# A change to a kernel

A Trainium2 kernel in raw Bass. Each change is traced through the code before it is run; then its result is given, and at the end why.

## The inputs

From the reference program:

~~~python
kernel_name = 'mk_sandwich_d2_jaxref_r8_7b5e5b'
~~~

The reference program's inputs, by name, type and shape:

~~~text
L0_attn_x: float32 [8, 256, 128]
L0_attn_w_qkv: float32 [384, 128]
L0_attn_w_out: float32 [128, 128]
L0_attn_b_out: float32 [128]
L0_attn_norm_g: float32 [1, 16, 1, 1]
L0_attn_norm_b: float32 [1, 16, 1, 1]
L0_ffn_Wqkv: float32 [6, 128, 3072]
L0_ffn_q_scale: float32 [6, 64]
L0_ffn_k_scale: float32 [6, 64]
L0_ffn_Wo: float32 [6, 1024, 128]
L0_ffn_ln_g: float32 [6, 128]
L0_ffn_ln_b: float32 [6, 128]
L0_ffn_W1: float32 [6, 128, 682]
L0_ffn_b1: float32 [6, 682]
L0_ffn_W2: float32 [6, 341, 128]
L0_ffn_b2: float32 [6, 128]
L1_attn_Wq: float32 [128, 128]
L1_attn_Wk: float32 [128, 128]
L1_attn_Wv: float32 [128, 128]
L1_attn_Wo: float32 [128, 128]
L1_attn_rel_emb: float32 [32, 16]
L1_ffn_gate_w: float32 [128, 8]
L1_ffn_gate_b: float32 [8]
L1_ffn_w1: float32 [8, 128, 512]
L1_ffn_b1: float32 [8, 512]
L1_ffn_w2: float32 [8, 512, 128]
L1_ffn_b2: float32 [8, 128]
~~~

## The kernel

This version passes the check below. Parts that the changes do not touch are left out, as marked.

~~~python
from contextlib import ExitStack
import concourse.bass as bass
from concourse import mybir
from concourse.alu_op_type import AluOpType as ALU
ACT = mybir.ActivationFunctionType
F32 = mybir.dt.float32
BF16 = mybir.dt.bfloat16
AX = mybir.AxisListType.X
P = 128
B, S, DIM, H = 8, 256, 128, 16
TOK = B * S
DEPTH = 6
ITEMS = DEPTH * B
DH = 64
PAIRS = H // 2
WIN = 32
NW = S // WIN
FF = int(DIM * 4 * 2 / 3)
FFR = FF - 2 * P
HD = DIM // H
# ... lines 21 to 42 left out
JOBS = [job for y in range(4)
        for job in ((0, range(y, H, 4)), (1, range(y, H // 2, 4)), (1, range(H // 2 + y, H, 4)))]
NJ = len(JOBS)
LAG = 4
GATE_OPS, TAIL_OPS = 13, 6
def wait(eng, s, value):
    if not isinstance(value, int) or value > 0:
        eng.wait_ge(s, value)
def build(nc, a, out):
    ctx = ExitStack()
    with ctx:
        def sb(name, shape, dt=F32):
            return ctx.enter_context(nc.sbuf_tensor(name, shape, dt))
        def sem(name):
            return ctx.enter_context(nc.semaphore(name))
        bank = [ctx.enter_context(nc.psum_tensor(f"bank{i}", [P, 512], F32)) for i in range(3)]
# ... lines 59 to 61 left out
        lnbank = ctx.enter_context(nc.psum_tensor("lnbank", [P, 512], F32))
        vbank = lnbank
# ... lines 64 to 67 left out
        ident, onesm, blk = const("ident"), const("onesm"), const("blk")
# ... lines 69 to 80 left out
        wqk = sb("wqk", [P, 2 * H * DH])
        wv = sb("wv", [P, H * DH])
# ... lines 83 to 94 left out
        n2 = sb("n2", [P, 2, H])
        rn = sb("rn", [P, 2, H])
        n2m = sb("n2m", [P, H])
# ... lines 98 to 107 left out
        ge = sb("ge", [P, 3, S])
        hT = sb("hT", [P, 3, S])
        vflat = vp[:, :, :, :].rearrange("p w q n -> p (w q n)")
        qTf = qT[:, :, :].rearrange("p a t -> p (a t)")
        aoTf = aoT[:, :, :].rearrange("p a t -> p (a t)")
# ... lines 113 to 120 left out
        bias = sb("bias", [P, H, S])
        sh = sb("sh", [P, 2, 512])
        px = sb("px", [P, 2, 512])
        pT = sb("pT", [P, 2, 512])
        ao = sb("ao", [P, 2, 512])
        biasf = bias[:, :, :].rearrange("p h t -> p (h t)")
        shf, pxf, pTf, aof = (t[:, :, :].rearrange("p a n -> p (a n)") for t in (sh, px, pT, ao))
        homes = ((biasf[:, 0:1024], biasf[:, 1024:2048], biasf[:, 2048:3072]),
                 (biasf[:, 3072:4096], qTf[:, 0:1024], qTf[:, 1024:2048]),
                 (shf, aoTf[:, 0:1024], aoTf[:, 1024:2048]),
# ... lines 131 to 138 left out
        bout = sb("bout", [P, 1])
        tabf = tab[:, :, :, :, :].rearrange("p l k r d -> p (l k r d)")
        mw2 = [f[:, 0:NE * EF // 2].rearrange("p (e c n) -> p e c n", e=NE // 2, c=4) for f in (kTf, tabf)]
        relv = sb("relv", [WIN, H])
# ... lines 143 to 160 stand in the diff
        mb1 = sb("mb1", [P, NE, 4])
        mb2 = sb("mb2", [P, NE, DIM])
        s4xn = (t1[:, 0, :], lnt[:, :])
        s4x = ao[:, 0, :]
        s4xt = (t1[:, 1, :], aoTf[:, 0:512])
# ... lines 166 to 169 left out
        cmp1, cmp2, cmp3 = (ge[:, i, :].rearrange("p (i n) -> p i n", i=4) for i in range(3))
        cmp4 = hT[:, 0, :].rearrange("p (i n) -> p i n", i=4)
# ... lines 172 to 180 left out
        yn = px[:, 0, :]
        outs = px[:, 1, :]
        ld_tables = sem("ld_tables")
        ld_const, ld_x, ld_s1, ld_vec = sem("ld_const"), sem("ld_x"), sem("ld_s1"), sem("ld_vec")
        ld_qk = [[sem(f"ld_{n}{half}") for half in range(2)] for n in "qk"]
        ld_v = sem("ld_v")
        ld_o, ld_w1, ld_w2 = sem("ld_o"), sem("ld_w1"), sem("ld_w2")
        ld_s3, ld_s4, ld_gate = sem("ld_s3"), sem("ld_s4"), sem("ld_gate")
# ... lines 189 to 191 left out
        cleared, tab_done, masks_cast = sem("cleared"), sem("tab_done"), sem("masks_cast")
        ln_mean, ln_d, ln_sq, ln_var, ln_eps, ln_rstd, ln_wide, ln_done = (
            sem("ln_" + n) for n in ("mean", "d", "sq", "var", "eps", "rstd", "wide", "done"))
        s1 = {n: sem("s1_" + n) for n in ("wt", "wts", "xt", "x", "qkv", "sb", "kv", "sb2", "g", "bd", "u", "pr", "n2",
                                          "n2m", "nr", "rn", "qg", "o", "os", "y", "ys", "x1")}
        z_ready = sem("z_ready")
        xs_ready = sem("xs_ready")
        p_full, v_full, t_full = sem("p_full"), sem("v_full"), sem("t_full")
# ... lines 200 to 206 left out
        pt_full, pt_done = sem("pt_full"), sem("pt_done")
        ot_full, ot_done = sem("ot_full"), sem("ot_done")
        o_full, rd_done, ao_done = sem("o_full"), sem("rd_done"), sem("ao_done")
# ... lines 210 to 216 stand in the diff
        s1bank = bank + [obank[:, 0, :], obank[:, 1, :], lnbank]
        def group(stream, j):
            return stream[:, 2 * j:2 * j + 2, :].rearrange("p b t -> p (b t)")
        block = ctx.enter_context(nc.Block())
        @block.sync
        def _(sp):
# ... lines 223 to 227 left out
            for col, name in enumerate(("L0_attn_norm_g", "L0_attn_norm_b")):
                per_head = a[name].rearrange("o h c d -> h (o c d)")
                sp.dma_start(nrm[:, col:col + 1], bass.AP(per_head.tensor, 0, [[1, H], [0, HD], [1, 1]])).then_inc(ld_s1, 16)
# ... lines 231 to 236 left out
            def load_qk(l, kind, half):
                lo = kind * H * DH + half * 512
                sp.dma_start(wqk[:, lo:lo + 512], a["L0_ffn_Wqkv"][l, :, lo:lo + 512]).then_inc(ld_qk[kind][half], 16)
            def load_v(l):
                sp.dma_start(wv[:, :], a["L0_ffn_Wqkv"][l, :, 2 * H * DH:3 * H * DH]).then_inc(ld_v, 16)
# ... lines 242 to 248 left out
            for half in range(2):
                for kind in range(2):
                    load_qk(0, kind, half)
            load_v(0)
            sp.wait_ge(cleared, 1)
# ... lines 254 to 258 left out
            for half, t in ((0, b1a), (1, b1g)):
                for c in range(3):
                    n = P if c < 2 else FFR
                    lo = half * FF + c * P
                    sp.dma_start(t[0:n, c, :], a["L0_ffn_b1"][:, lo:lo + n].rearrange("l p -> p l"), allow_slow_non_contiguous=True).then_inc(ld_vec, 16)
            sp.wait_ge(s3["ub"], 1)
# ... lines 265 to 271 left out
            def load_xs(t, b, odd):
# ... lines 273 to 276 left out
                wait(sp, v_full, 4 * t - 4)
                sp.dma_start(xs[0:64, odd, WIN:KW], Z[0:64, b, :]).then_inc(xs_ready, 16)
                sp.dma_start(xs[64:P, odd, WIN + 1:KW], Z[64:P, b, 0:S - 1]).then_inc(xs_ready, 16)
            def spread_values(t, j, slot):
                w = 2 * j + 2 * slot
                for o in range(2):
                    rows = slice(64 * o + WIN * slot, 64 * o + WIN * slot + WIN)
                    sp.dma_start(vp[rows, w].rearrange("p q n -> p (q n)"),
                                 vp[rows, 2 * j + 1].rearrange("p q n -> p (q n)")).then_inc(v_even[w // 4], 16)
            def layer(l, first, last):
                for n in range(B):
# ... lines 288 to 313 left out
                    if n == B - 1 and not last:
                        sp.wait_ge(v_full, 4 * t + 4)
# ... lines 316 to 323 left out
            sp.dma_start(bias[:, :, :], bass.AP(relu_dram.ap().tensor, 0, [[1, P], [384, H], [1, S]])).then_inc(rel_in, 16)
            for l in range(1, DEPTH - 1):
                layer(l, False, False)
            layer(DEPTH - 1, False, True)
# ... lines 328 to 337 stand in the diff
            for e in range(NE):
                sp.dma_start(mw2[e // 4][:, e % 4], a["L1_ffn_w2"][e].rearrange("(c p) n -> p c n", p=P)).then_inc(ld_s4, 16)
            outv = out.rearrange("(g b) (i p) m -> g p (b i) m", b=2, p=P)
# ... lines 341 to 345 left out
        def _(pe):
            def ln_mean_pe(src, w, u, b=lnbank):
                wait(pe, ln_done, u)
                nc.tensor.matmul(b[:, 0:w], onesm, src, start=True, stop=True).then_inc(ln_mean, 1)
            def ln_var_pe(w, u, b=lnbank):
# ... lines 351 to 354 left out
            def ln_wide_pe(w, u, b=lnbank):
                pe.wait_ge(ln_rstd, u + 1)
                for i in range(w // P):
                    mm = nc.tensor.transpose(b[:, i * P:i * P + P], lnr[:, i:i + 1].broadcast_to([P, P]), ident)
# ... lines 359 to 361 left out
            for c in range(4):
                mm = nc.tensor.transpose(bank[1][:, c * P:c * P + P], w1raw[:, c, :], ident)
            mm.then_inc(s1["wt"], 1)
            nc.tensor.matmul(bank[2][0:H, 0:384], relv[:, :], const("onehot")[0:WIN, :], start=True, stop=True).then_inc(s3["u"], 1)
            pe.wait_ge(ld_x, 16)
            pe.wait_ge(s1["wts"], 1)
            pe.wait_ge(s3["ub"], 1)
            def mean1(src, b):
                nc.tensor.matmul(b[:, :], onesm, src, start=True, stop=True).then_inc(ln_mean, 1)
# ... lines 371 to 375 left out
            def wide1(j, n, b):
                pe.wait_ge(ln_rstd, unit1(j, n) + 1)
                for i in range(4):
                    mm = nc.tensor.transpose(b[:, i * P:i * P + P], s1lnr[:, j, i:i + 1].broadcast_to([P, P]), ident)
                mm.then_inc(ln_wide, 1)
            def visit1(j, k):
                one, two = s1bank[2 * j], s1bank[2 * j + 1]
                if k == 0:
                    for i in range(4):
                        mm = nc.tensor.transpose(one[:, i * P:i * P + P], xin[:, 4 * j + i, :], ident)
# ... lines 386 to 435 left out
                if k == 12:
                    pe.wait_ge(s1["ys"], j + 1)
# ... lines 438 to 451 left out
            def projection(t, s, odd):
                r, half, kind = s // 4, (s // 2) % 2, s % 2
                if s == 0:
                    pe.wait_ge(xs_ready, 32 * t + 32)
                if s < 4:
                    pe.wait_ge(ld_qk[kind][half], (t // B) * 16 + 16)
# ... lines 458 to 460 left out
                lo = kind * H * DH + half * 512
# ... lines 462 to 472 left out
            def values(i, w, odd):
# ... lines 474 to 480 left out
                mm.then_inc(v_full, 1)
            def scores(i, k):
# ... lines 483 to 485 left out
                for q in range(4):
                    for w in range(4):
                        lo = r * P + w * WIN
                        for o in range(2):
                            own = slice(64 * o, 64 * o + 64)
                            keys = kT[own, 4 * g + q, lo:lo + 2 * WIN].rearrange("p (s j) -> p s j", s=2)
                            mm = nc.tensor.matmul(sbank[WIN * w:WIN * w + WIN, o, q * DH:q * DH + DH],
                                                  qT[own, 4 * g + q, lo:lo + WIN],
                                                  keys if w % 2 else keys[:, ::-1, :], start=False, stop=True,
                                                  skip_group_check=True)
# ... lines 496 to 517 left out
            def turn_out(i, k):
                pe.wait_ge(ao_done, 4 * i + k + 1)
                for q in range(4):
                    mm = nc.tensor.transpose(obank[:, 1, q * P:q * P + P], ao[:, k % 2, q * P:q * P + P], ident)
# ... lines 522 to 531 left out
            def hidden(i, c):
# ... lines 533 to 538 left out
                for half in range(2):
                    mm = nc.tensor.matmul(bank[2][0:n, half * S:half * S + S], w1[:, half * FF + c * P:half * FF + c * P + n],
                                          lnt[:, S:2 * S], start=True, stop=True)
                mm.then_inc(hd_full, 1)
            def contract(i):
                pe.wait_ge(h_done, 3 * i + 3)
                pe.wait_ge(ld_w2, (i // B) * 32 + 32)
                for c in range(3):
                    mm = nc.tensor.matmul(bank[2][:, 0:S], w2[:, c, :], hT[:, c, :], start=(c == 0), stop=(c == 2))
                mm.then_inc(ct_full, 1)
            def step(t, odd, p0, p1, p2, p3=True):
                i, f = t - 1, t - 2
                for s in range(8):
                    if p0:
                        projection(t, s, odd)
# ... lines 554 to 573 left out
                    if s in (3, 5, 7) and p0:
                        values(t, s // 2 - 1, odd)
                    if s == 1 and p1:
                        values(i, 3, 1 - odd)
# ... lines 578 to 598 left out
            for t in range(4, ITEMS - 1, 2):
                step(t, 0, True, True, True)
                step(t + 1, 1, True, True, True)
            step(ITEMS, 0, False, True, True)
            step(ITEMS + 1, 1, False, False, True)
            def project3(b, k, u):
                wait(pe, s3["part"], 2 * b + k)
                if k == 0:
                    pe.wait_ge(ln_done, u + 2)
                if k < 2:
                    for n in range(2):
                        mm = nc.tensor.matmul(lnbank[:, n * S:n * S + S], s3w[:, (2 * k + n) * P:(2 * k + n) * P + P], s3xn,
                                              start=True, stop=True)
                else:
                    for n in range(2):
                        mm = nc.tensor.matmul(lnbank[:, n * P:n * P + P], s3xn[:, n * P:n * P + P], s3w[:, 4 * P:5 * P],
# ... lines 615 to 624 stand in the diff
                    wait(pe, s3["v"], b)
                    ln_mean_pe(Z[:, b, :], S, u)
                if slot in (1, 4):
                    ln_var_pe(S, u + slot // 4)
                if slot in (2, 5):
                    ln_wide_pe(S, u + slot // 5)
                if slot == 3:
                    pe.wait_ge(x2_ready, b + 1)
                    ln_mean_pe(X[:, b, :], S, u + 1)
                if slot in (6, 7, 8):
                    project3(b, slot - 6, u)
            def finish(b, slot, u):
                if slot == 8:
                    wait(pe, s3["part"], min(2 * b + 4, 2 * B))
                    pe.wait_ge(ln_done, u)
                    out3(b)
                if slot == 9:
                    pe.wait_ge(s3["ys"], b + 1)
                    wait(pe, s3["v"], min(b + 2, B))
                    ln_mean_pe(s3y, S, u)
                if slot == 10:
                    ln_var_pe(S, u)
                if slot == 11:
                    ln_wide_pe(S, u)
            def scores3(b, odd, y):
                if y == 0:
                    pe.wait_ge(s3["qk"], 2 * b + 2)
                    pe.wait_ge(s3["qm"], b + 1)
                wait(pe, s3["mx"], NJ * b + 3 * y)
                for r in range(2):
                    w = P * (r + 1)
                    for g in range(4):
                        rows = slice(WIN * g, WIN * g + WIN)
                        mm = nc.tensor.matmul(quad[:, g, P * r:P * r + w], qm[rows, odd, y, r * P:r * P + P],
                                              s3k[odd][rows, 0:w], start=True, stop=True)
                mm.then_inc(s3["full"], 1)
            def turn3(n):
                pe.wait_ge(s3["px"], n + 1)
                wait(pe, s3["pts"], n)
# ... lines 664 to 669 stand in the diff
                y = m // 3
# ... lines 671 to 694 stand in the diff
                for m in range(NJ if next_batch else NJ + 4):
# ... lines 696 to 701 stand in the diff
                        prepare(b + 1, m, u if batch_before else LN_S3 + 2)
# ... lines 703 to 718 stand in the diff
            scores3(0, 0, 0)
            step3(0, 0, True, False)
            for b in range(1, B - 2, 2):
                step3(b, 1, True, True)
# ... lines 723 to 753 left out
            for g in range(B // 2):
# ... lines 755 to 760 left out
                for i in range(4):
                    mm = nc.tensor.transpose(bank[1][:, i * P:i * P + P], s4x[:, i * P:i * P + P], ident)
# ... lines 763 to 771 left out
        def _(act):
# ... lines 773 to 777 left out
            nc.scalar.copy(w1t, bank[1][:, :]).then_inc(s1["wts"], 1)
# ... lines 779 to 782 left out
            def visit1(j, k):
                one, two = s1bank[2 * j], s1bank[2 * j + 1]
                if k == 0:
                    act.wait_ge(s1["xt"], j + 1)
                    nc.scalar.copy(group(X, j), one[:, :]).then_inc(s1["x"], 1)
                if k in NORMS1:
                    square1(j, NORMS1.index(k))
                if k == 4:
                    act.wait_ge(s1["qkv"], j + 1)
                    nc.scalar.copy(s1b[j], one[:, :])
                    nc.scalar.copy(s1kv[j][:, 0:2, :].rearrange("p i n -> p (i n)"), two[:, :]).then_inc(s1["sb"], 1)
                if k == 5:
                    act.wait_ge(s1["kv"], j + 1)
                    nc.scalar.copy(s1kv[j][:, 2:4, :].rearrange("p i n -> p (i n)"), one[:, :]).then_inc(s1["sb2"], 1)
# ... lines 797 to 805 left out
                if k == 11:
                    act.wait_ge(s1["y"], j + 1)
                    nc.scalar.activation(s1b[j], two[:, :], ACT.Identity, bias=bout[:, :]).then_inc(s1["ys"], 1)
# ... lines 809 to 814 left out
            def take_values(i, j):
                act.wait_ge(v_full, 4 * i + j + 1)
                if j < 3:
                    wait(act, o_full, 4 * i - 2 + j)
                nc.scalar.copy(vp[:, 2 * j + 1, :, 0:DH], vbank[:, :].rearrange("p (a d) -> p a d", d=DH)).then_inc(v_done, 1)
            def take_turned(i, c, s):
                r, half, kind = c // 4, (c // 2) % 2, c % 2
                act.wait_ge(t_full, 8 * i + c + 1)
                wait(act, sc_full, 4 * i + half - (3 if c in (0, 2) else 1))
                src = bank[(s + 1) % 2][:, :].rearrange("p (a n) -> p a n", a=4)
                pairs = slice(4 * half, 4 * half + 4)
                if kind == 0:
                    last = nc.scalar.copy(qT[:, pairs, r * P:r * P + P], src)
                else:
                    lo = WIN + r * P
                    last = nc.scalar.copy(kT[:, pairs, lo:lo + P], src)
                last.then_inc(t_done, 1)
            def exps(i, k):
                act.wait_ge(sh_done, 4 * i + k + 1)
                wait(act, pt_full, 4 * i + k - 1)
                nc.scalar.activation(px[:, k % 2, :], sh[:, k % 2, :], ACT.Exp).then_inc(px_done, 1)
            def take_probs(i, k):
                act.wait_ge(pt_full, 4 * i + k + 1)
                wait(act, o_full, 4 * i + k - 1)
                nc.scalar.copy(pT[:, k % 2, :], obank[:, 0, :]).then_inc(pt_done, 1)
            def take_out(i, k):
# ... lines 841 to 844 left out
                nc.scalar.copy(aoT[:, 4 * g:4 * g + 4, r * P:r * P + P],
                               obank[:, 1, :].rearrange("p (a n) -> p a n", a=4)).then_inc(ot_done, 1)
            def gelu(i, c):
                n = P if c < 2 else FFR
                act.wait_ge(hd_full, 3 * i + c + 1)
                nc.scalar.activation(ge[0:n, c, :], bank[2][0:n, S:2 * S], ACT.Gelu,
                                     bias=b1g[0:n, c, bass.ds(i // B, 1)]).then_inc(ge_done, 1)
            def step(t, odd, p0, p1, p2, p3=True):
                i, f = t - 1, t - 2
                for s in range(8):
# ... lines 855 to 868 left out
                    if s == 1 and p2:
                        act.wait_ge(z1_done, f + 1)
                        nc.scalar.copy(xf[0:64, :], Z[0:64, f % B, :])
                        nc.scalar.copy(xf[64:P, 1:S], Z[64:P, f % B, 0:S - 1]).then_inc(xf_ready, 1)
# ... lines 873 to 884 left out
            act.wait_ge(cleared, 1)
# ... lines 886 to 890 left out
            for t in range(4, ITEMS - 1, 2):
                step(t, 0, True, True, True)
                step(t + 1, 1, True, True, True)
            step(ITEMS, 0, False, True, True)
            step(ITEMS + 1, 1, False, False, True)
            def prepare(b, odd, slot, u):
                if slot in (0, 3):
                    ln_sq_act(S, u + slot // 3)
# ... lines 899 to 905 stand in the diff
                    act.wait_ge(s3["y"], b + 1)
                    nc.scalar.copy(s3y, lnbank[:, S:2 * S]).then_inc(s3["ys"], 1)
                if slot == 9:
                    ln_sq_act(S, u)
            def take_turned3(n):
                act.wait_ge(s3["ptf"], n + 1)
                wait(act, s3["pv"], n - 1)
                nc.scalar.copy(pT[:, n % 2, :], bank[2][:, :]).then_inc(s3["pts"], 1)
            def exps3(b, m):
                n = NJ * b + m
                r, heads = JOBS[m]
# ... lines 917 to 951 stand in the diff
            step3(0, 0, True, False)
            for b in range(1, B - 2, 2):
                step3(b, 1, True, True)
# ... lines 955 to 959 left out
            def token_sources(g):
                if g < B // 2:
                    wait(act, s4["xt"], g)
                    nc.scalar.copy(s4x, group(X, g)).then_inc(s4["xc"], 1)
# ... lines 964 to 969 left out
            for g in range(B // 2):
# ... lines 971 to 973 left out
                nc.scalar.copy(s4xt[g % 2], bank[1][:, :]).then_inc(s4["xts"], 1)
# ... lines 975 to 986 left out
        def _(dve):
            tt, red = nc.vector.tensor_tensor, nc.vector.tensor_reduce
            def ln_d_dve(src, w, u, b=lnbank):
                dve.wait_ge(ln_mean, u + 1)
                tt(lnd[:, 0:w], src, b[:, 0:w], ALU.subtract).then_inc(ln_d, 1)
            def ln_eps_dve(w, u, b=lnbank):
# ... lines 993 to 995 left out
            def ln_out_dve(dst, w, u, b=lnbank):
                dve.wait_ge(ln_wide, u + 1)
                tt(dst, lnd[:, 0:w], b[:, 0:w], ALU.mult).then_inc(ln_done, 1)
            nc.vector.memset(w2[:, 2, :], 0.0)
            nc.vector.memset(hT[:, 2, :], 0.0)
            nc.vector.memset(xs[:, :, :], 0.0)
            nc.vector.memset(xf[:, :], 0.0)
            nc.vector.memset(kT[:, :, :], 0.0).then_inc(cleared, 1)
# ... lines 1004 to 1009 left out
            tt(uh[:, :], bank[2][0:H, 0:384], const("neg")[0:H, :], ALU.add).then_inc(s3["ub"], 1)
            def centre1(src, j, n, b):
                dve.wait_ge(ln_mean, unit1(j, n) + 1)
                tt(s1c[j], src, b[:, :], ALU.subtract).then_inc(ln_d, 1)
# ... lines 1014 to 1017 left out
            def out1(dst, j, n, b):
                dve.wait_ge(ln_wide, unit1(j, n) + 1)
                tt(dst, s1c[j], b[:, :], ALU.mult).then_inc(ln_done, 1)
            def visit1(j, k):
# ... lines 1022 to 1029 left out
                if k == 6:
                    dve.wait_ge(s1["g"], j + 1)
                    tt(s1bd[j], two[:, :].rearrange("p (c n) -> p c n", c=4), blk.unsqueeze(1).broadcast_to([P, 4, P]), ALU.mult)
                    nc.vector.tensor_scalar(s1bv[:, j, :], one[:, 0:4].rearrange("p (b o) -> p b o", o=2)[:, :, 0], nrm[:, 1:2], None,
                                            ALU.mult).then_inc(s1["bd"], 1)
                if k == 7:
                    dve.wait_ge(s1["u"], j + 1)
                    tt(s1a[j], s1b[j], one[:, :], ALU.mult).then_inc(s1["pr"], 1)
# ... lines 1038 to 1040 left out
                if k == 9:
                    dve.wait_ge(s1["nr"], j + 1)
                    nc.vector.reciprocal(s1c[j], s1d[j]).then_inc(s1["rn"], 1)
                    dve.wait_ge(s1["rn"], j + 1)
                    tt(s1f[j], s1b[j], s1c[j], ALU.mult).then_inc(s1["qg"], 1)
# ... lines 1046 to 1087 left out
            def parts(t, c):
# ... lines 1089 to 1094 left out
                tt(qk[:, both, :].rearrange("p o (h d) -> p o h d", d=DH),
                   heads(bank[c % 2][:, :]).unsqueeze(1).broadcast_to([P, 2, PAIRS, DH]),
                   table.broadcast_to([P, 2, PAIRS, DH]), ALU.mult).then_inc(parts_done, 1)
            def norms(t, m):
                lo = square_of(2 * m)
                wait(dve, rn_done, 4 * t + m - 1)
                red(n2[:, m % 2, :], qk[:, lo:lo + 2, :].rearrange("p a (h d) -> p (a h) d", d=DH), AX, ALU.add).then_inc(n2_raw, 1)
            def by_pair(ap):
                return ap.rearrange("p (q o n) -> p o q n", o=2, n=DH)
            def shift_scores(i, k):
# ... lines 1105 to 1110 left out
                tt(by_pair(sh[:, k % 2, :]), sc, m.unsqueeze(3).broadcast_to([P, 2, 4, DH]), ALU.subtract).then_inc(sh_done, 1)
# ... lines 1112 to 1117 left out
            def divide_out(i, k):
# ... lines 1119 to 1122 left out
                nc.vector.reciprocal(r, o[:, :, :, DH]).then_inc(rd_done, 1)
                dve.wait_ge(rd_done, 4 * i + k + 1)
                wait(dve, ot_full, 4 * i + k - 1)
                tt(by_pair(ao[:, b, :]), o[:, :, :, 0:DH], r.unsqueeze(3).broadcast_to([P, 2, 4, DH]),
                   ALU.mult).then_inc(ao_done, 1)
# ... lines 1128 to 1131 left out
            def scale_norm(i):
# ... lines 1133 to 1135 left out
                nc.vector.tensor_scalar(lnt[:, S:2 * S], lnt[:, 0:S], lng[:, l], lnb[:, l], ALU.mult, ALU.add).then_inc(ffn_in, 1)
            def gate(i, c):
# ... lines 1138 to 1140 left out
                nc.vector.scalar_tensor_tensor(out=hT[0:n, c, :], in0=bank[2][0:n, 0:S], scalar=b1a[0:n, c, l],
                                               in1=ge[0:n, c, :], op0=ALU.add, op1=ALU.mult).then_inc(h_done, 1)
# ... lines 1143 to 1147 left out
            def step(t, odd, p0, p1, p2, p3=True):
# ... lines 1149 to 1183 left out
            for t in range(4, ITEMS - 1, 2):
                step(t, 0, True, True, True)
                step(t + 1, 1, True, True, True)
            step(ITEMS, 0, False, True, True)
            step(ITEMS + 1, 1, False, False, True)
            step(ITEMS + 2, 0, False, False, False)
            def prepare(b, odd, slot, u):
# ... lines 1191 to 1205 left out
                if slot in (6, 7):
                    n = slot - 6
                    dve.wait_ge(s3["proj"], 3 * b + n + 1)
                    tt(s3part[:, n, :], lnbank[:, :], const("rope")[:, 512 * n:512 * n + 512], ALU.mult).then_inc(s3["part"], 1)
                    dve.wait_ge(s3["part"], 2 * b + n + 1)
                    if n == 0:
                        wait(dve, s3["qm"], b)
                    tt((s3q, s3k[odd])[n], s3part[:, n, 0:S], s3part[:, n, S:2 * S], ALU.add).then_inc(s3["qk"], 1)
            def finish(b, slot, u):
                x = X[:, b, :]
                if slot == 9:
                    ln_d_dve(s3y, S, u)
# ... lines 1218 to 1223 left out
            def shift3(b, m):
                n = NJ * b + m
                r, heads = JOBS[m]
                w = P * (r + 1)
                dve.wait_ge(s3["full"], 4 * b + m // 3 + 1)
                wait(dve, s3["px"], n - 2)
                for x, h in enumerate(heads):
                    last = nc.vector.tensor_tensor_reduce(out=s3sh[n % 3][:, x * w:x * w + w], in0=quad[:, h // 4, P * r:P * r + w],
# ... lines 1232 to 1265 stand in the diff
            step3(0, 0, True, False)
            for b in range(1, B - 2, 2):
                step3(b, 1, True, True)
# ... lines 1269 to 1291 left out
            def by_expert(ap):
                return ap.unsqueeze(2).broadcast_to([P, 4, NE])
# ... lines 1294 to 1297 left out
            def by_token(ap):
                return ap.unsqueeze(2).broadcast_to([P, 4, DIM])
            def gate_logits(g):
                dve.wait_ge(s4["gate"], g + 1)
                link(tt(lg[:, :, :], bank[0][:, 0:4 * NE].rearrange("p (i e) -> p i e", i=4),
                        gb[:, :].unsqueeze(1).broadcast_to([P, 4, NE]), ALU.add))
                link(red(g1[:, :], lg[:, :, :], AX, ALU.max))
                link(tt(lh[:, :, :], lg[:, :, :], by_expert(g1[:, :]), ALU.subtract))
            def choose(g):
                dve.wait_ge(s4["ex"], g + 1)
                link(red(g1[:, :], pe_[:, :, :], AX, ALU.add))
                link(nc.vector.reciprocal(g2[:, :], g1[:, :]))
                link(tt(pr_[:, :, :], pe_[:, :, :], by_expert(g2[:, :]), ALU.mult))
                other = pr_[:, :, :].unsqueeze(2).broadcast_to([P, 4, NE, NE])
                own = pr_[:, :, :].unsqueeze(3).broadcast_to([P, 4, NE, NE])
                link(tt(square(cmp1[:, :, :]), other, own, ALU.is_ge))
                link(tt(square(cmp2[:, :, :]), other, own, ALU.is_gt))
                link(tt(cmp3[:, :, :], cmp1[:, :, :], const("lower").unsqueeze(1).broadcast_to([P, 4, NE * NE]), ALU.mult))
                link(tt(cmp4[:, :, :], cmp2[:, :, :], const("upper").unsqueeze(1).broadcast_to([P, 4, NE * NE]), ALU.mult))
# ... lines 1317 to 1319 left out
            def centre_out(g):
                dve.wait_ge(s4["acc"], (NE - 1) * g + NE - 1)
                link_tail(red(st[:, 0, :], tokens(acc[:, :]), AX, ALU.add))
                link_tail(nc.vector.tensor_scalar(st[:, 1, :], st[:, 0, :], 1.0 / DIM, None, ALU.mult))
                link_tail(tt(tokens(yc), tokens(acc[:, :]), by_token(st[:, 1, :]), ALU.subtract))
            def variance_out(g):
                dve.wait_ge(s4["ysq"], g + 1)
                link_tail(red(st[:, 2, :], tokens(ysq), AX, ALU.add))
                link_tail(nc.vector.tensor_scalar(st[:, 3, :], st[:, 2, :], 1.0 / DIM, 1e-5, ALU.mult, ALU.add))
            def result(g):
                dve.wait_ge(s4["rs"], g + 1)
                link_tail(tt(tokens(yn), tokens(yc), by_token(rs[:, :]), ALU.mult))
# ... lines 1332 to 1336 left out
            for g in range(B // 2):
# ... lines 1338 to 1345 left out
                for e in range(NE):
                    dve.wait_ge(s4["of"], NE * g + e + 1)
                    ob = (bank[4][:, :], obank[:, 0, :])[e % 2]
                    tt(tokens(ob2[:, e % 2, :]), tokens(ob), mb2[:, e, :].unsqueeze(1).broadcast_to([P, 4, DIM]), ALU.add)\
# ... lines 1350 to 1352 left out
                    tt(tokens(oms[:, e % 2, :]), tokens(ob2[:, e % 2, :]), msk[:, :, e:e + 1].broadcast_to([P, 4, DIM]), ALU.mult)\
# ... lines 1354 to 1359 left out
        def _(pool):
# ... lines 1361 to 1363 left out
            def rotate(t, m):
                pair = rot[:, 2 * m:2 * m + 2, :]
                lo = swapped_of(2 * m)
# ... lines 1367 to 1369 left out
                swapped = qk[:, lo:lo + 2, :].rearrange(halves, o=2, d=DH // 2)[:, :, ::-1, :]
# ... lines 1371 to 1378 left out
                tt(whole, whole, rn[:, m % 2, :].unsqueeze(2).broadcast_to([P, H, DH]), ALU.mult).then_inc(rot_done, 1)
# ... lines 1380 to 1385 left out
            def step(t, odd, p0, p1, p2, p3=True):
# ... lines 1387 to 1394 left out
            step(3, 1, True, True, True)
            for t in range(4, ITEMS - 1, 2):
                step(t, 0, True, True, True)
# ... lines 1398 to 1408 stand in the diff
                nc.gpsimd.tensor_scalar(dst[:, :, 0, :], src[:, :, 1, :], -1.0, None, ALU.mult)
                last = nc.gpsimd.tensor_copy(dst[:, :, 1, :], src[:, :, 0, :])
            last.then_inc(s3["w"], 1)
            def mask_q(b, odd):
                pool.wait_ge(s3["qk"], 2 * b + 1)
                wait(pool, s3["full"], 4 * b - 4)
                for r in range(2):
                    back = s3q.rearrange("p (r t) -> p r t", r=2)[:, r, ::-1]
                    last = tt(qm[:, odd, :, r * P:r * P + P], back.unsqueeze(1).broadcast_to([P, 4, P]),
                              const("headm").unsqueeze(2).broadcast_to([P, 4, P]), ALU.mult)
                last.then_inc(s3["qm"], 1)
            def step3(b, next_batch, batch_before):
                u = 3 * b + (LN_S3 + 1)
                if next_batch:
# ... lines 1423 to 1425 left out
                if batch_before:
                    inverse_deviations(S, u + 2 if next_batch else u)
# ... lines 1428 to 1451 left out
def constants():
# ... lines 1453 to 1456 left out
    c["ident"] = np.eye(P, dtype=f)
    c["onesm"] = np.full((P, P), 1.0 / DIM, f)
    head = np.arange(P) // HD
    c["blk"] = (head[:, None] == head[None, :]).astype(f)
    c["headm"] = (head[:, None] % 4 == np.arange(4)[None, :]).astype(f)
    half = np.arange(0, DH, 2, dtype=f)
    inv_freq = (f(1.0) / f(10000.0) ** (half / f(DH))).astype(f)
# ... lines 1464 to 1466 left out
    base = (half + f(0.4 * DH)) / f(1.4 * DH)
    power = (t - f(S // 2)) / f(WIN // 2)
# ... lines 1469 to 1475 left out
    inv_freq = (f(1.0) / f(10000.0) ** (np.arange(0, HD, 2, dtype=f) / f(HD))).astype(f)
    emb = t[:, None] * inv_freq[None, :]
    emb = np.tile(np.concatenate([emb, emb], -1), (1, H)).T
    cos, sin, down = np.cos(emb), np.sin(emb), f(1.0 / math.sqrt(HD))
# ... lines 1480 to 1491 left out
    c["ones"] = np.ones((P, WIN), f)
    c["mhalf"] = np.full((P, H), -0.5, f)
    packed = np.concatenate([c[n].astype(f) for n, _ in WIDTHS], 1)
    q, key = np.arange(WIN)[:, None], np.arange(2 * WIN)[None, :] - WIN
    hidden = np.where((key > q) | (key < q - WIN), -1e30, 0.0)
    def own_first(m):
        return np.concatenate([m[:, WIN:], m[:, :WIN]], 1)
    tile = np.tile(np.concatenate([own_first(hidden), hidden] * 2, 0), (1, PAIRS))
    first = tile.copy()
    first[0:WIN] = np.tile(own_first(np.where(key < 0, -1e30, hidden)), (1, PAIRS))
# ... lines 1502 to 1522 left out
~~~

## The check

Each version is built for the chip and then run in the instruction-level simulator with its race detector on. The run must end, and the outputs must be finite and agree with the reference within bounds. A version can fail by a data race, a semaphore race, a deadlock, NaN or inf, wrong values, a read of memory that it has not written, or a refusal by the build. The simulator fills memory that was never written with NaN and refuses most reads of bytes that still belong to an earlier tile.

## Change 1, to the kernel above

~~~diff
--- before.py
+++ after.py
@@ -143,18 +143,18 @@
         uh = sb("uh", [H, 384])
         relu_dram = nc.dram_tensor("rel_by_distance", [H, 384], F32)
         s3w = wqk[:, 0:5 * P]
-        s3wo = wv[:, 0:4 * P].rearrange("p (g n) -> p g n", g=4)
+        s3wo = wv[:, 0:P]
         s3xn = t1[:, 0, 0:S]
         s3part = qn
-        dn, rdn = (sb(n, [P, 2, 2, 2, 4]) for n in ("dn", "rdn"))
+        dn, rdn = (sb(n, [P, 2, 2 * H]) for n in ("dn", "rdn"))
+        rdw = sb("rdw", [P, 2, 2 * P])
         s3q, s3k = t1[:, 1, 0:S], (t1[:, 1, S:2 * S], t1[:, 0, S:2 * S])
         qm = rotf[:, 0:8 * S].rearrange("p (o y t) -> p o y t", o=2, y=4)
         vs = qTf[:, 0:4 * H * WIN].rearrange("p (o i h n) -> p o i h n", o=2, i=2, h=H)
-        s3ot = aoTf[:, 0:4 * S].rearrange("p (y t) -> p y t", y=4)
-        s3y = aoTf[:, 4 * S:5 * S]
+        s3ot, s3y = aoTf[:, 0:S], aoTf[:, S:2 * S]
         s3px = (px[:, 0, :], px[:, 1, :], ao[:, 0, :])
         s3sh = (sh[:, 0, :], sh[:, 1, :], ao[:, 1, :])
-        s3raw = [t.rearrange("p c t -> p (c t)")[:, 0:2 * S] for t in (ge[:, :, :], hT[:, :, :])]
+        s3raw = ge[:, 0, :]
         mw1 = vflat[:, 0:NE * EF].rearrange("p (e f) -> p e f", e=NE)
         gw = sb("gw", [P, NE])
         gb = sb("gb", [P, NE])
@@ -210,7 +210,7 @@
         z1_done, xf_ready, ffn_in = sem("z1_done"), sem("xf_ready"), sem("ffn_in")
         ge_done, h_done = sem("ge_done"), sem("h_done")
         s3 = {n: sem("s3_" + n) for n in ("w", "proj", "part", "qk", "qm", "v", "full", "mx", "px", "rdn", "raw",
-                                          "rdw", "ptf", "pts", "pv", "ot", "y", "ys", "u", "ub")}
+                                          "rdb", "rdw", "ptf", "pts", "pv", "ot", "y", "ys", "u", "ub")}
         x2_ready, x3_ready = sem("x2_ready"), sem("x3_ready")
         s4 = {n: sem("s4_" + n) for n in ("gate", "xc", "xt", "xts", "d", "ex", "hf", "relu", "of", "ofr", "om", "acc",
                                           "ysq", "t", "rs", "out")}
@@ -328,10 +328,8 @@
             sp.wait_ge(p_full, 8 * ITEMS)
             for k, name in ((0, "L1_attn_Wq"), (2, "L1_attn_Wk"), (4, "L1_attn_Wv")):
                 sp.dma_start(s3w[:, k * P:k * P + P], a[name]).then_inc(ld_s3, 16)
-            sp.wait_ge(cleared, 2)
-            src = a["L1_attn_Wo"].rearrange("(g y d) n -> g d y n", g=4, y=4)
-            for g in range(4):
-                sp.dma_start(s3wo[WIN * g:WIN * g + HD, :, :], src[g]).then_inc(ld_s3, 16)
+            sp.wait_ge(v_full, 4 * ITEMS)
+            sp.dma_start(s3wo, a["L1_attn_Wo"]).then_inc(ld_s3, 16)
             sp.wait_ge(o_full, 4 * ITEMS)
             sp.wait_ge(parts_done, 8 * ITEMS)
             sp.dma_start(mw1, a["L1_ffn_w1"].rearrange("e m f -> m e f")).then_inc(ld_s4, 16)
@@ -615,10 +613,8 @@
                                               start=True, stop=True)
                 mm.then_inc(s3["proj"], 1)
             def out3(b):
-                pe.wait_ge(s3["ot"], 2 * b + 2)
-                for g in range(4):
-                    mm = nc.tensor.matmul(lnbank[:, S:2 * S], s3wo[:, g, :], s3ot[:, g, :], start=(g == 0), stop=(g == 3))
-                mm.then_inc(s3["y"], 1)
+                pe.wait_ge(s3["ot"], b + 1)
+                nc.tensor.matmul(lnbank[:, S:2 * S], s3wo, s3ot, start=True, stop=True).then_inc(s3["y"], 1)
             def prepare(b, slot, u):
                 if slot == 0:
                     pe.wait_ge(z_ready, b + (ITEMS + 1))
@@ -664,6 +660,9 @@
                 for q in range(4):
                     mm = nc.tensor.transpose(bank[2][:, q * P:q * P + P], s3px[n % 3][:, q * P:q * P + P], ident)
                 mm.then_inc(s3["ptf"], 1)
+            def placed(odd, kb, h):
+                lo = WIN * h + WIN - HD - HD * (h % 4)
+                return vs[:, odd, kb, :, :].rearrange("p h n -> p (h n)")[:, lo:lo + WIN]
             def weigh3(n):
                 b, m = n // NJ, n % NJ
                 r, heads = JOBS[m]
@@ -671,24 +670,20 @@
                 pe.wait_ge(s3["pts"], n + 1)
                 if m == 0:
                     pe.wait_ge(s3["v"], b + 1)
-                if m in (0, 6):
-                    wait(pe, s3["ot"], 2 * b - 1 + m // 6)
-                lo = (y % 2) * S + r * P
+                    wait(pe, s3["ot"], b - 1)
+                lo = r * P
                 for kb in range(r + 1):
                     for x, h in enumerate(heads):
                         row, q = WIN * (h // 4), x * (r + 1) + kb
-                        mm = nc.tensor.matmul(bank[y // 2][row:row + WIN, lo:lo + P], vs[:, b % 2, kb, h, :],
-                                              pT[:, n % 2, q * P:q * P + P], start=(kb == 0), stop=(kb == r))
+                        mm = nc.tensor.matmul(bank[b % 2][row:row + WIN, lo:lo + P], placed(b % 2, kb, h),
+                                              pT[:, n % 2, q * P:q * P + P], start=(y == 0 and kb == 0), stop=(y == 3 and kb == r),
+                                              skip_group_check=True)
                 mm.then_inc(s3["pv"], 1)
-            def spread_inverses(b, half):
-                pe.wait_ge(s3["rdn"], 2 * b + half + 1)
-                pe.wait_ge(s3["raw"], 2 * b + half + 1)
-                for y in range(2):
-                    for r in range(2):
-                        lo = y * S + r * P
-                        for g in range(4):
-                            mm = nc.tensor.matmul(bank[half][WIN * g:WIN * g + WIN, lo:lo + P],
-                                                  rdn[:, half, y, r, g:g + 1].broadcast_to([P, WIN]), ident, start=True, stop=True)
+            def spread_inverses(b):
+                pe.wait_ge(s3["rdb"], b + 1)
+                pe.wait_ge(s3["raw"], b + 1)
+                for r in range(2):
+                    mm = nc.tensor.transpose(bank[b % 2][:, r * P:r * P + P], rdw[:, b % 2, r * P:r * P + P], ident)
                 mm.then_inc(s3["rdw"], 1)
             def step3(b, odd, next_batch, batch_before):
                 u = 3 * b + (LN_S3 + 1)
@@ -696,6 +691,10 @@
                     n = NJ * b + m
                     if 2 <= n <= NJ * B + 1:
                         turn3(n - 2)
+                    if m in (2, 5, 8):
+                        scores3(b, odd, m // 3 + 1)
+                    if m == NJ - 1 and next_batch:
+                        scores3(b + 1, 1 - odd, 0)
                     if 3 <= n <= NJ * B + 2:
                         weigh3(n - 3)
                     if next_batch:
@@ -703,16 +702,10 @@
                     if batch_before:
                         finish(b - 1, m, u + 2 if next_batch else u)
                     if m == 3 and batch_before:
-                        spread_inverses(b - 1, 1)
-                    if m == 9:
-                        spread_inverses(b, 0)
+                        spread_inverses(b - 1)
                     if m == 15:
-                        spread_inverses(b, 1)
-                    if m in (2, 5, 8):
-                        scores3(b, odd, m // 3 + 1)
-                    if m == NJ - 1 and next_batch:
-                        scores3(b + 1, 1 - odd, 0)
-            pe.wait_ge(ld_s3, 16 * 7)
+                        spread_inverses(b)
+            pe.wait_ge(ld_s3, 16 * 4)
             pe.wait_ge(s3["w"], 1)
             for slot in range(9):
                 prepare(0, slot, LN_S3)
@@ -899,7 +892,7 @@
                 if slot == 8:
                     act.wait_ge(s3["proj"], 3 * b + 3)
                     wait(act, s3["pv"], NJ * b - NJ)
-                    nc.scalar.copy(vs[:, odd, :, :, 0:HD], lnbank[:, 0:2 * P].rearrange("p (i h d) -> p i h d", i=2, h=H))\
+                    nc.scalar.copy(vs[:, odd, :, :, WIN - HD:WIN], lnbank[:, 0:2 * P].rearrange("p (i h d) -> p i h d", i=2, h=H))\
                         .then_inc(s3["v"], 1)
             def finish(b, slot, u):
                 if slot == 8:
@@ -917,35 +910,34 @@
                 w = P * (r + 1)
                 act.wait_ge(s3["mx"], n + 1)
                 wait(act, s3["ptf"], n - 2)
-                if m in (0, 6):
-                    wait(act, s3["rdn"], 2 * b - 1 + m // 6)
+                if m == 0:
+                    wait(act, s3["rdn"], b - 1)
                 for x, h in enumerate(heads):
-                    g = h // 4
                     last = nc.scalar.activation(s3px[n % 3][:, x * w:x * w + w], s3sh[n % 3][:, x * w:x * w + w], ACT.Exp,
                                                 bias=mx[:, n % 3, x:x + 1], scale=-1.0,
-                                                accum_out=dn[:, m // 6, (m // 3) % 2, r, g:g + 1])
+                                                accum_out=dn[:, b % 2, H * r + h:H * r + h + 1])
                 last.then_inc(s3["px"], 1)
-            def take_raw(b, half):
-                act.wait_ge(s3["pv"], NJ * b + 6 * half + 6)
-                wait(act, s3["ot"], 2 * b - 1 + half)
-                nc.scalar.copy(s3raw[half].rearrange("p (c t) -> p c t", c=4),
-                               bank[half][:, :].rearrange("p (c t) -> p c t", c=4)[:, :, ::-1]).then_inc(s3["raw"], 1)
+            def take_raw(b):
+                act.wait_ge(s3["pv"], NJ * b + NJ)
+                wait(act, s3["ot"], b)
+                nc.scalar.copy(s3raw.rearrange("p (r t) -> p r t", r=2),
+                               bank[b % 2][:, 0:S].rearrange("p (r t) -> p r t", r=2)[:, :, ::-1]).then_inc(s3["raw"], 1)
             def step3(b, odd, next_batch, batch_before):
                 u = 3 * b + (LN_S3 + 1)
                 for m in range(NJ if next_batch else NJ + 3):
                     n = NJ * b + m
+                    if m < NJ:
+                        exps3(b, m)
+                    if 2 <= n <= NJ * B + 1:
+                        take_turned3(n - 2)
                     if batch_before:
                         finish(b - 1, m, u + 2 if next_batch else u)
                     if next_batch:
                         prepare(b + 1, 1 - odd, m, u if batch_before else LN_S3 + 2)
-                    if m < NJ:
-                        exps3(b, m)
-                    if 2 <= n <= NJ * B + 1:
-                        take_turned3(n - 2)
                     if m == 2 and batch_before:
-                        take_raw(b - 1, 1)
-                    if m in (8, 14):
-                        take_raw(b, m // 14)
+                        take_raw(b - 1)
+                    if m == 14:
+                        take_raw(b)
             act.wait_ge(s3["w"], 1)
             for slot in range(9):
                 prepare(0, 0, slot, LN_S3)
@@ -1232,34 +1224,35 @@
                                                           in1=bias[:, h, S - w:S], scale=-1.0, scalar=3e38, op0=ALU.add,
                                                           op1=ALU.min, accum_out=mx[:, n % 3, x:x + 1])
                 last.then_inc(s3["mx"], 1)
-            def invert(b, half):
-                dve.wait_ge(s3["px"], NJ * b + 6 * half + 6)
-                wait(dve, s3["rdw"], 2 * b - 1 + half)
-                flat = [t[:, half].rearrange("p y r g -> p (y r g)") for t in (rdn, dn)]
-                nc.vector.reciprocal(flat[0], flat[1]).then_inc(s3["rdn"], 1)
-            def divide3(b, half):
-                dve.wait_ge(s3["rdw"], 2 * b + half + 1)
+            def invert(b):
+                dve.wait_ge(s3["px"], NJ * b + NJ)
+                nc.vector.reciprocal(rdn[:, b % 2, :], dn[:, b % 2, :]).then_inc(s3["rdn"], 1)
+                dve.wait_ge(s3["rdn"], b + 1)
+                wait(dve, s3["rdw"], b - 1)
+                nc.vector.tensor_copy(rdw[:, b % 2, :].rearrange("p (h d) -> p h d", d=HD),
+                                      rdn[:, b % 2, :].unsqueeze(2).broadcast_to([P, 2 * H, HD])).then_inc(s3["rdb"], 1)
+            def divide3(b):
+                dve.wait_ge(s3["rdw"], b + 1)
                 wait(dve, s3["y"], b)
-                tt(aoTf[:, 512 * half:512 * half + 512].rearrange("p (c t) -> p c t", c=4),
-                   s3raw[half].rearrange("p (c t) -> p c t", c=4),
-                   bank[half][:, :].rearrange("p (c t) -> p c t", c=4)[:, :, ::-1], ALU.mult).then_inc(s3["ot"], 1)
+                tt(s3ot.rearrange("p (r t) -> p r t", r=2), s3raw.rearrange("p (r t) -> p r t", r=2),
+                   bank[b % 2][:, 0:S].rearrange("p (r t) -> p r t", r=2)[:, :, ::-1], ALU.mult).then_inc(s3["ot"], 1)
             def step3(b, odd, next_batch, batch_before):
                 u = 3 * b + (LN_S3 + 1)
                 for m in range(NJ if next_batch else NJ + 4):
                     if m < NJ:
                         shift3(b, m)
                     if m == 2 and batch_before:
-                        invert(b - 1, 1)
-                    if m in (8, 14):
-                        invert(b, m // 14)
+                        invert(b - 1)
+                    if m == 14:
+                        invert(b)
                     if next_batch:
                         prepare(b + 1, 1 - odd, m, u if batch_before else LN_S3 + 2)
                     if batch_before:
                         finish(b - 1, m, u + 2 if next_batch else u)
                     if m == 3 and batch_before:
-                        divide3(b - 1, 1)
-                    if m in (9, 15):
-                        divide3(b, m // 15)
+                        divide3(b - 1)
+                    if m == 15:
+                        divide3(b)
             dve.wait_ge(rel_in, 16)
             for slot in range(9):
                 prepare(0, 0, slot, LN_S3)
@@ -1398,11 +1391,9 @@
                 step(t + 1, 1, True, True, True)
             step(ITEMS, 0, False, True, True)
             step(ITEMS + 1, 1, False, False, True)
-            pool.wait_ge(v_full, 4 * ITEMS)
-            nc.gpsimd.memset(wv[:, 0:4 * P], 0.0).then_inc(cleared, 1)
             pool.wait_ge(o_full, 4 * ITEMS)
             nc.gpsimd.memset(qTf[:, 0:4 * H * WIN], 0.0)
-            pool.wait_ge(ld_s3, 16 * 7)
+            pool.wait_ge(ld_s3, 16 * 4)
             for k in (0, 2):
                 src = s3w[:, k * P:k * P + P].rearrange("p (h o d) -> p h o d", o=2, d=HD // 2)
                 dst = s3w[:, k * P + P:k * P + 2 * P].rearrange("p (h o d) -> p h o d", o=2, d=HD // 2)
~~~

### Trace

1. Diff, hunk by hunk.
 - Declarations: `s3wo` becomes `wv[:, 0:P]`; `dn`, `rdn` become [P, 2, 32]; new `rdw` is [P, 2, 256]; `s3ot`, `s3y` become 256 columns each of `aoTf`; `s3raw` becomes `ge[:, 0, :]`. New semaphore `rdb`.
 - SP: one Wo load replaces four, after `v_full`; the `cleared` 2 wait goes.
 - PE: `out3` is one matmul; `placed` is a sliding window over `vs`; `weigh3` gathers all four y into `bank[b % 2]`, rows 32g, columns r*P; `spread_inverses` is two transposes per batch; `scores3` moves ahead of `weigh3`; `ld_s3` threshold becomes 64.
 - ACT: values go to columns 24:32 of each `vs` slot; `accum_out` column is 16r+h; `take_raw` runs once per batch; `exps3`/`take_turned3` move first.
 - DVE: `invert` adds a broadcast copy to `rdw`; `divide3` runs once per batch.
 - Pool: the `wv` memset goes; `ld_s3` becomes 64.

2. Loads. Do the counts agree? Three DMAs Wq, Wk, Wv plus one Wo give 4×16 = 64, which both PE and Pool await. The Wo load overwrites `wv` after `sp.wait_ge(v_full, 4 * ITEMS)`, so the last value projections have read it. The removed memset was needed only for padding rows; `s3wo` now has 128 real rows. Old source rows `(g y d)` equal 8h+d with h = 4g+y, the order now used. Any other reader of `cleared` at 2 would be in left-out lines; the printed waits use 1.

3. `placed`. lo = 32h + 24 − 8(h%4), length 32. For h=0: 24..56, head 0's values at offset 0, then head 1's columns 0..24. For h=3: 96..128, values at offset 24. For h=12: 408..440; h=15: 480..512, inside the 512 columns. The zeros come from `nc.gpsimd.memset(qTf[:, 0:4 * H * WIN], 0.0)`, 2048 columns = 2·2·16·32, and ACT's `prepare` writes only `WIN - HD:WIN`. So each matmul puts head h at rows 32g + 8y .. +8 and zeros on the other 24 rows of its quadrant. The packing therefore relies on real accumulation over y in each quadrant.

4. Does the accumulation hold? `start=(y == 0 and kb == 0)`. JOBS begins: m=0 (r=0, heads 0,4,8,12), m=1 (r=1, heads 0,4), m=2 (r=1, heads 8,12), m=3 (r=0, heads 1,5,9,13), and so on.
 - m=0, b=0: four matmuls with start on `bank[0]`, quadrants 0..3, columns 0:128. Bits set there.
 - m=1: kb=0, heads 0 and 4, start=True, quadrants 0 and 1, columns 128:256. The Trainium skill's PSUM page states that a starting matmul clears the written bits of the whole 2 KiB bank in the quadrants it writes, not just of its own columns. Columns 0:128 share that bank with 128:256 (`bank` tensors are [P, 512] F32, exactly 2 KiB). Their bits in quadrants 0 and 1 are cleared; the data stays. kb=1 then adds onto 128:256 correctly.
 - m=2: the same clears quadrants 2 and 3.
 - m=3: y=1, r=0, start=False, columns 0:128. Bits are clear, so the matmul overwrites. Head 1's window is zero on rows 0..8, so rows 0..8 of quadrant 0, head 0's output, become 0. Heads 4, 8 and 12 are lost likewise.
 - m=4, m=5: y=1, r=1, start=False, bits on 128:256 are still set: accumulation is right. m=6 and m=9 add to columns 0:128 correctly, since m=3 set the bits.

5. Could an ordering save it? PE writes land in issue order, and `weigh3(n)` is issued in increasing n, so m=1 always lies between m=0 and m=3. `skip_group_check=True` changes no flag. The old code was clear of this: each quadrant's group (kb 0, then kb 1) ended before another start in that quadrant. Every batch repeats the pattern: heads 0, 4, 8, 12 contribute zero for 128 of the 256 tokens.

6. Is the wrong value finite? `take_raw` copies zeros for those rows, `divide3` multiplies by finite inverses, and Wo sums them. The result is finite but lacks a quarter of the heads in half the tokens.

7. Inverses. `dn` column 16r+h is broadcast eightfold to column 128r + 8h + d; the transpose puts it on row 8h+d, matching the packing. All 32 columns of a batch are written: r=0 by four jobs of four heads, r=1 by eight jobs of two. `dn` reuse: `exps3` m=0 waits `rdn` ≥ b−1, batch b−2's inversion. `rdw` reuse waits `rdw` ≥ b−1, batch b−2's transposes. The read of `rdn` after its write waits `rdn` ≥ b+1. The transposes wait `rdb` ≥ b+1.

8. Bank reuse. `weigh3` at m=0 of b waits `ot` ≥ b−1, so `divide3(b−2)` has finished with `bank[b % 2]`. `spread_inverses` waits `raw` ≥ b+1 before overwriting. During step b, ACT and DVE read `bank[(b-1) % 2]` while PE weighs into the other. `s3raw` is single: `take_raw(b)` waits `ot` ≥ b. `s3ot` is single: `divide3(b)` waits `y` ≥ b, and `out3(b)` waits `ot` ≥ b+1. No unordered pair appears.

9. Deadlock? In step b+1, PE m=2 issues weigh of batch b's m=11, needing `pts` 12b+12 from ACT's m=1. ACT's `take_raw` follows at m=2 with `pv` 12b+12; PE m=3 then needs `raw` and `rdb`, both from m=2. DVE m=3 needs `rdw` from PE m=3. Moved `scores3` at m=2 needs `mx` 12b+3, from DVE `shift3` m=2, whose `px` threshold is 12b. The last batch: weigh of m=11 at PE m=14, `take_raw` and `invert` at 14, spread and divide at 15; PE and DVE run 16 slots, ACT 15. No cycle.

10. Space and operands: growth is 2048 + 256 bytes per partition, and the total cannot be formed from the printed lines. The matmul output rows start at 0/32/64/96, width 32, and the broadcast copy is SBUF to SBUF.

11. Weighing. Synchronisation, layout and counts hold in the printed lines. The start flag at m=1 and m=2 clears the bits of the r=0 columns on every schedule, so m=3 overwrites instead of adding. The forecast is finite but wrong outputs.

Verdict before the run: it gives wrong values (chance of passing: 7 in 100).

### Result

The version failed with a data race.

~~~text
PsumBankConflict: PSUM bank conflict (core 0): PE WRITE(lnbank) and the earlier Activation READ(lnbank) both use PSUM bank 7, partitions 0-31, and nothing orders them: the earlier instruction is Activation instruction #1955 and engine PE is only synchronized with Activation instructions through #1954.
Prior Instruction I-30549 : ACT TensorCopy wait:S[s3_pv]>=12 out=[dt.float32@qT_set+24:[[2048, 128], [32, 32], [1, 8]]] in=[dt.float32@lnbank_set:[[512, 128], [1, 256]]]  update:S[s3_v]++1
Current Instruction I-23086 :  PE Matmult wait:S[ln_done]>=66 out=[dt.float32@lnbank_set:[[512, 128], [1, 256]]] in=[dt.float32@aoT_set+256:[[2048, 128], [1, 256]], dt.float32@cst_set+128:[[2868, 128], [1, 128]]] start_tensor_calc=True stop_tensor_calc=True tile_size=(128, 128) tile_position=(0, 0)  update:S[ln_mean]++1
~~~

## Trying a fix

The PE line is the mean matmul of `finish(0, 9)`: it reads `s3y` and writes `lnbank` columns 0:256. The Activation line is the value copy of `prepare(2, ..., 8)`; its wait `s3_pv` >= 12 is `NJ * b - NJ` for b=2, and it makes the third `s3["v"]` increment. `finish` waits only for `min(b + 2, B)` = 2. The old order hid this: `weigh3` at PE m=9 waited for `pts` from `take_turned3` at ACT m=8, behind that copy. The change moved `take_turned3` ahead. The repair counts the copy itself, so batch b needs `min(b + 3, B)`; restoring the ACT order would undo an intended line. Separately, step 4 of the trace found that starts at m=1 and m=2 clear the bits of the r=0 columns; only m=0 may start, and it covers all four quadrants.

~~~diff
--- before.py
+++ after.py
@@ -637,5 +637,5 @@
                 if slot == 9:
                     pe.wait_ge(s3["ys"], b + 1)
-                    wait(pe, s3["v"], min(b + 2, B))
+                    wait(pe, s3["v"], min(b + 3, B))
                     ln_mean_pe(s3y, S, u)
                 if slot == 10:
@@ -677,5 +677,5 @@
                         row, q = WIN * (h // 4), x * (r + 1) + kb
                         mm = nc.tensor.matmul(bank[b % 2][row:row + WIN, lo:lo + P], placed(b % 2, kb, h),
-                                              pT[:, n % 2, q * P:q * P + P], start=(y == 0 and kb == 0), stop=(y == 3 and kb == r),
+                                              pT[:, n % 2, q * P:q * P + P], start=(m == 0 and kb == 0), stop=(y == 3 and kb == r),
                                               skip_group_check=True)
                 mm.then_inc(s3["pv"], 1)
~~~

The wait now covers the copy made at ACT m=8, whose inputs PE issues by m=8, so no cycle appears; `min` keeps the last batches at 8. With one start per quadrant and batch, r=1 finds clear bits and overwrites first, then every later y adds. No space is added. Remaining risk: another order that the old ACT sequence supplied, or a left-out line that depends on the old `ot` or `cleared` counts. Chance of passing: 82 in 100.

The patched version passed the check.

The run confirms that both edits together pass; it tested neither alone, and the patched version was not run on a chip. The threshold cures the race: it counts the copy that the matmul has to follow, adds no other order and keeps the new ACT order and the single gather per batch. Whether a left-out line needs more than this rests on the passing run, not on the printed lines.

## Why change 1 failed

An access on another engine is covered when some wait counts it, or counts an instruction that is ordered after it. A wait met by another instruction of that engine therefore covers the access only while that engine's order puts the access earlier. Here ACT's order, `prepare` before `take_turned3`, protected `lnbank` before the change. A chip could be harmed: the Trainium skill's PSUM page makes a TensorE write at the same time as a ScalarE read in one bank and quadrant a collision with wrong data, and here the bytes are the same too.

The second fault has its own rule, from the same page: a start clears the written bits of its whole bank in the quadrants it writes, so a sum still open in other columns is overwritten. The old code closed each sum before another start in its quadrant.

The trace in hindsight. Step 1 recorded "`exps3`/`take_turned3` move first", and no later step followed it. Step 8 checked `bank[b % 2]`, `s3raw` and `s3ot`, never `lnbank`, yet ended "No unordered pair appears"; step 11 repeated that synchronisation held. Both are false. The assumption was that reordering one engine's stream leaves the explicit waits sufficient. Counting the increments of `s3["v"]` against the threshold in `finish` would have shown otherwise.

The fault in steps 4 to 6 stands by the PSUM page. Its wrong values never reached the comparison with the reference, because the race in `step3(1, …)` stopped the simulator first. The patched version has `start=(m == 0 and kb == 0)`: one start per quadrant and batch, with columns 128:256 first overwritten through cleared bits, so it lacks this fault.

To carry over. When a change reorders instructions on one engine, list each wait elsewhere that is met by an instruction that moved ahead of others. Then recount whether the waits, with the new order, still cover the accesses it used to follow, in every shared buffer and PSUM bank, including those the diff does not name.
